# A change to a kernel

A Trainium2 kernel in raw Bass. Each change is traced through the code before it is run; then its result is given, and at the end why.

## The inputs

From the reference program:

~~~python
kernel_name = 'mk_recurrent_d2_jaxref_r8_15bdc5'
~~~

The reference program's inputs, by name, type and shape:

~~~text
L0_attn_x: float32 [2, 1024, 256]
L0_attn_time_maa_x: float32 [1, 1, 256]
L0_attn_time_maa_w: float32 [1, 1, 256]
L0_attn_time_maa_k: float32 [1, 1, 256]
L0_attn_time_maa_v: float32 [1, 1, 256]
L0_attn_time_maa_r: float32 [1, 1, 256]
L0_attn_time_maa_g: float32 [1, 1, 256]
L0_attn_time_maa_w1: float32 [256, 160]
L0_attn_time_maa_w2: float32 [5, 32, 256]
L0_attn_time_decay: float32 [1, 1, 256]
L0_attn_time_decay_w1: float32 [256, 64]
L0_attn_time_decay_w2: float32 [64, 256]
L0_attn_time_faaaa: float32 [4, 64]
L0_attn_W_r: float32 [256, 256]
L0_attn_W_k: float32 [256, 256]
L0_attn_W_v: float32 [256, 256]
L0_attn_W_g: float32 [256, 256]
L0_attn_W_o: float32 [256, 256]
L0_attn_ln_gamma: float32 [256]
L0_attn_ln_beta: float32 [256]
L0_ffn_w_gate: float32 [256, 1024]
L0_ffn_w_up: float32 [256, 1024]
L0_ffn_w_down: float32 [1024, 256]
L1_attn_w_in: float32 [1024, 256]
L1_attn_w_param: float32 [1032, 256]
L1_attn_w_out: float32 [256, 512]
L1_ffn_w_gate: float32 [1024, 256]
L1_ffn_w_up: float32 [1024, 256]
L1_ffn_w_down: float32 [256, 1024]
~~~

## The kernel

This version passes the check below. Parts that the changes do not touch are left out, as marked.

~~~python
from contextlib import ExitStack
import concourse.bass as bass
from concourse import mybir
F32 = mybir.dt.float32
BF16 = mybir.dt.bfloat16
I8 = mybir.dt.int8
ALU = mybir.AluOpType
ACT = mybir.ActivationFunctionType
AX = mybir.AxisListType
P = 128
TOKENS, BATCH, C = 2048, 2, 256
T = 256
NT = TOKENS // T
NQ = T // P
CH = C // P
HEADS, HD = 4, 64
DMIX, NMIX, DDEC = 32, 5, 64
HID = 1024
# ... lines 19 to 28 left out
VEC = {n: i for i, n in enumerate(["maa_x", "maa_w", "maa_k", "maa_v", "maa_r", "maa_g", "decay", "bonus", "gamma", "beta"])}
FEAT = {"w": 0, "k": 1, "v": 2, "r": 3, "g": 4}
FILLS = [["xT", "mix_w", "dw", "k", "L0", "k0T", "p3g", "F0"],
         ["p0g", "mix_k", "p1g", "mix_g", "L1", "kv", "p3u", "yT"],
         ["p0u", "mix_r", "p1u", "r", "g", "p2g", "Y0", "s0"],
         ["a", "mix_v", "w", "v", "p2u", "Y1"],
         ["xT1", "csum", "C1", "bt0", "sc1", "ys1", "n1u", "n3u"],
         ["dt", "B0", "res0", "bt1", "sc3", "n0g", "n2g", "s1"],
         ["X0", "B1", "res1", "sc0", "st", "n0u", "n2u", "F1"],
         ["X1", "C0", "csT", "sc2", "ys0", "n1g", "n3g"]]
BANKS = len(FILLS)
RING = BANKS // 2
BANK = {n: b for b, names in enumerate(FILLS) for n in names}
NTH = {n: i + 1 for names in FILLS for i, n in enumerate(names)}
PER = [len(names) for names in FILLS]
LAST_FILLS = ["xT1", "dt", "X0", "X1", "csum", "B0", "B1", "C0", "C1", "n0g", "n0u", "n1g", "n1u", "res0", "res1",
# ... lines 45 to 54 stand in the diff
class Tile:
    def __init__(self, reg, off=0, first=False, last=False):
        self.reg, self.off, self.first, self.last = reg, off, first, last
    def count(self, per, n):
        return n + per * self.off if self.reg is None else self.reg * per + (n + per * self.off)
    def place(self, name):
        if self.last:
            i = LAST_FILLS.index(name)
            return i % BANKS, FILLED_BEFORE[i % BANKS] + i // BANKS + 1
        if self.first:
            return FIRST[name]
        b = BANK[name]
        return b, self.count(PER[b], NTH[name] + EXTRA[b])
    def at(self):
        return self.off if self.reg is None else self.reg + self.off
    def next(self):
        return Tile(self.reg, self.off + 1)
def build_block(nc, A):
    with ExitStack() as ctx:
        def sb(name, shape, dt=F32):
            return ctx.enter_context(nc.sbuf_tensor(name, shape, dt))
        def sem(name):
            return ctx.enter_context(nc.semaphore(name))
        W = {n: sb("sb_" + n, list(A[n].shape)) for n in A
             if n not in ("x", "out", "cs_dram", "x_dram", "w_mix2b", "w_dec2")}
        low = sb("sb_mix2b_dec2", [P, C])
        W["w_mix2b"], W["w_dec2"] = low[0:DMIX, :], low[DDEC:P, :]
        vec = W["vecs"]
# ... lines 83 to 85 left out
        before = sb("before", [P, P])
        head_reset = sb("head_reset", [P, NQ * SH])
        keep = sb("keep", [P, NT + 1])
        half_neg = sb("half_neg", [P, 8])
# ... lines 90 to 112 left out
        head_var = sb("head_var", [P, NQ * HEADS])
# ... lines 114 to 130 left out
        cs_col = sb("cs_col", [P, NQ * SCH])
        to_end = sb("to_end", [P, NQ * SCH])
        chunk_dec = sb("chunk_dec", [P, SCH])
        sp = [sb(f"sp{i}", [P, NQ * SH]) for i in range(4)]
        S1 = sb("S1", [P, SCH, SD])
        gate = sb("gate", [P, SH // 2, T])
        thB = [sb(f"thB{i}", [P, 512]) for i in range(2)]
        thFB = sb("thFB", [P, NQ * C])
        hidB = sb("hidB", [P, 8, T])
        Xnat = gate[:, :, :].rearrange("p a b -> p (a b)").rearrange("p (q n) -> p q n", q=NQ)
        Brow, Xrow = (hidB[:, 4 * i:4 * i + 4, :].rearrange("p a b -> p (a b)").rearrange(
            "p (q c d) -> p q c d", q=NQ, c=SCH) for i in range(2))
        xn1 = habs[:, 0:2, :]
        psum = ctx.enter_context(nc.psum_tensor("psum", [P, BANKS, 512], F32))
        def ps(t, name):
            return psum[:, t.place(name)[0], :]
# ... lines 147 to 153 stand in the diff
        pool_step = sem("pool_step")
        act_step = sem("act_step")
        dve_step = sem("dve_step")
        passed = sem("passed")
        carry_ready = sem("carry_ready")
        xn_ready = sem("xn_ready")
        xn1_ready = sem("xn1_ready")
        xxx_ready = sem("xxx_ready")
        a_ready = sem("a_ready")
        mix_ready = sem("mix_ready")
        g_tanh = sem("g_tanh")
        lev_ready = sem("lev_ready")
        lev_done = sem("lev_done")
        lev_taken = sem("lev_taken")
        sums_ready = sem("sums_ready")
# ... lines 169 to 220 left out
        def wait_freed(eng, t, name):
            b, n = t.place(name)
            eng.wait_ge(freed[b], n + 1)
        def free(ins, t, name):
            ins.then_inc(freed[t.place(name)[0]], 1)
        def flat(t):
            return t[:, :, :].rearrange("p a b -> p (a b)")
        def block_decay(s):
            return dec[:, BLOCKS[s]:BLOCKS[s] + CH * T // s]
        cs_dram, x_dram = A["cs_dram"], A["x_dram"]
        def rounds(eng, one):
            one(Tile(None, 0, first=True), None)
            with eng.Fori(1, NT) as it:
                one(Tile(it), Tile(it, -1))
            one(None, Tile(None, NT - 1, last=True))
        @block.sync
        def _(sp_):
            def load(names, group):
# ... lines 239 to 244 stand in the diff
                sp_.wait_ge(s, value)
                sp_.sem_inc(passed, 1)
            def one(a, b, last=False):
                if a:
                    wait(xn_ready, a.count(1, 1))
                    sp_.dma_start(X[:, :, :], tokens("x", a.at() * T if last else a.next().at() * T)).then_inc(x_loaded, 16)
                    wait(x1_saved, a.count(1, 1))
                    if b:
                        wait(xn1_ready, b.count(1, 1))
                    sp_.dma_start(x1[:, :, :], tokens("x", a.at() * T)).then_inc(x1_loaded, 16)
                if b:
                    wait_freed(sp_, b, "X1")
                    sp_.sem_inc(passed, 1)
                    wait(X_rows, b.count(16, 16))
                    sp_.dma_start(x_dram.rearrange("(q p n) -> p q n", q=NQ, p=P), Xnat).then_inc(X_stored, 16)
                    wait_freed(sp_, b, "csum")
                    sp_.sem_inc(passed, 1)
                    wait(cs_loaded, b.count(64, 16))
                    sp_.dma_start(cs_dram.rearrange("(q p h) -> p q h", q=NQ, p=P), cs_nat[:, :, :]).then_inc(cs_stored, 16)
                    wait(cs_stored, b.count(16, 32))
                    sp_.dma_start(cs16[:, :], cs_dram.rearrange("(c p) -> c p", p=P)).then_inc(cs_loaded, 16)
                    sp_.dma_start(flat(cs_row), cs_dram.partition_broadcast(P)).then_inc(cs_loaded, 16)
                    n = SEQ_T * SH
                    for q in range(NQ):
                        sp_.dma_start(cs_half[64 * q:64 * q + 64, :],
                                      cs_dram[q * n:(q + 1) * n].partition_broadcast(64)).then_inc(cs_loaded, 16)
                    wait(X_stored, b.count(16, 32))
                    sp_.dma_start(Xrow.rearrange("p q c d -> p (q c) d"),
                                  x_dram.rearrange("(c p d) -> p c d", p=P, d=SD)).then_inc(X_rows, 16)
                    wait(out_ready, b.count(1, 2))
                    sp_.dma_start(tokens("out", b.at() * T), thFB[:, :].rearrange("p (q c) -> p q c", q=NQ)).then_inc(
                        out_stored, 16)
            for s in (X_rows, X_stored, cs_stored, cs_loaded, out_stored):
                sp_.sem_inc(s, 16)
            for s in (x1_saved, out_ready):
# ... lines 280 to 292 stand in the diff
            one(None, Tile(None, NT - 1, last=True))
            sp_.wait_ge(out_stored, 16 * (NT + 1))
        @block.gpsimd
        def _(pool):
            steps = Steps(pool, pool_step)
            def did(ins):
                steps.did(ins)
                steps.after()
            g = nc.gpsimd
            did(g.memset(ident[:, :], 0.0))
            did(g.affine_select(out=ident[:, :], in_=ident[:, :], compare_op=ALU.not_equal, fill=1.0, base=0,
                                pattern=[[-1, P]], channel_multiplier=1))
            did(g.memset(half_neg[:, :], -0.5))
            g.memset(rstd[:, :], 1.0).then_inc(const_ready, 1)
            def rsqrt(count, out=rstd, var=var_eps, n=NQ):
                pool.wait_ge(var_ready, count)
                g.tensor_tensor(out[:, :], var[:, :], half_neg[:, 0:n], ALU.pow).then_inc(rstd_ready, 1)
            pool.wait_ge(const_ready, 2)
# ... lines 311 to 336 left out
            def one(a, b):
                if b:
                    pool.wait_ge(cs_loaded, b.count(64, 80))
                    pool.sem_inc(passed, 1)
                    g.affine_select(out=cs_row[:, :, :], in_=cs_row[:, :, :], compare_op=ALU.is_ge, fill=NEG, base=0,
                                    pattern=[[0, NQ * SCH], [1, P]], channel_multiplier=-1).then_inc(cs_masked, 1)
                if a:
                    rsqrt(a.count(3, 2))
                if b:
                    pool.wait_ge(cs_half_exp, b.count(1, 1))
                    wait_freed(pool, b, "C1")
                    g.tensor_tensor(cs_half[:, :], cs_half[:, :], BC[:, 1, :, :].rearrange("p t h -> p (t h)"),
                                    ALU.mult).then_inc(Cdec_ready, 1)
                if a:
                    rsqrt(a.count(3, 3), head_rstd, head_var, NQ * HEADS)
                    rsqrt(a.count(3, 4))
                steps.restart()
            rounds(pool, one)
        @block.scalar
        def _(act):
            steps = Steps(act, act_step)
            a_ = nc.scalar
            def ffn_tanh(t, name, buf, ready, made=None):
# ... lines 360 to 362 left out
                a_.activation(buf[:, :], ps(t, name + "g")[:, :], ACT.Tanh, scale=0.5).then_inc(ready, 1)
            def ffn_abs(t, n):
                wait_freed(act, t, f"p{n}u")
                if n >= 2:
                    act.wait_ge(beats_ready, t.count(1, 1))
                i = 2 * (n % 2)
                a_.activation(habs[:, i:i + 2, :], hid[:, 2 * n:2 * n + 2, :], ACT.Abs).then_inc(abs_ready, 1)
            def copy(t, dst, name, parts):
                wait_filled(act, t, name)
                free(a_.activation(dst, ps(t, name)[:, :].rearrange("p (h t) -> p h t", h=parts), ACT.Identity), t, name)
            def bc(t, name, which, pair):
                wait_filled(act, t, name)
                src = ps(t, name)[:, :].rearrange("p (m s t) -> p m s t", m=2, s=NQ)
                for par in range(2):
                    for s in range(NQ):
                        cols = BC[64 * s:64 * s + 64, which, :, :].rearrange("p t (m e) -> p e m t", e=2)
                        ins = a_.activation(cols[:, par, 2 * pair:2 * pair + 2, :],
                                            src[64 * par:64 * par + 64, :, s, :], ACT.Identity)
                free(ins, t, name)
            def x_copy(t, q):
                act.wait_ge(X_stored, t.count(16, 16))
                wait_filled(act, t, f"X{q}")
                free(a_.activation(Xnat[:, q, :], ps(t, f"X{q}")[:, :], ACT.Identity), t, f"X{q}")
            def xnT_copy(t):
                wait_filled(act, t, "xT")
                free(a_.activation(xnT[:, :, 1:T + 1], ps(t, "xT")[:, :].rearrange("p (h t) -> p h t", h=CH),
                                   ACT.Identity), t, "xT")
            def one(a, b):
                def res_tanhs(n):
                    wait_filled(act, b, f"res{n}")
                    a_.activation(gate[:, 2 * n:2 * n + 2, :].rearrange("p a b -> p (a b)"), ps(b, f"res{n}")[:, :],
                                  ACT.Tanh, scale=0.5).then_inc(res_tanh, 1)
                def L_exps(s):
                    act.wait_ge(cs_masked, b.count(1, 1))
                    for n in range(s * SCH, (s + 1) * SCH):
                        ins = a_.activation(cs_row[:, n, :], cs_row[:, n, :], ACT.Exp, bias=cs_col[:, n:n + 1])
                    ins.then_inc(L_exp, 1)
                def rank_tanh():
                    wait_filled(act, a, "a")
                    a_.activation(aT[:, :], ps(a, "a")[:, 0:T], ACT.Tanh).then_inc(a_ready, 1)
                    free(a_.activation(aT4, ps(a, "a")[0:DMIX, T:2 * T], ACT.Tanh), a, "a")
                def x1_kept():
                    act.wait_ge(x1_ready, b.count(1, 1))
                    act.wait_ge(out_ready, b.count(1, 1))
                    a_.activation(flat(x1_prev), flat(x1), ACT.Identity).then_inc(x1_saved, 1)
                def softplus():
                    wait_filled(act, b, "dt")
                    steps.did(a_.activation(sp[0][:, :], ps(b, "dt")[:, 0:NQ * SH], ACT.Abs))
                    steps.after()
                    steps.did(a_.activation(sp[1][:, :], sp[0][:, :], ACT.Exp, scale=-1.0))
                    steps.after()
                    a_.activation(sp[2][:, :], sp[1][:, :], ACT.Ln, bias=1.0).then_inc(soft_ready, 1)
                def decay_tanh():
                    wait_filled(act, a, "dw")
                    free(a_.activation(decT, ps(a, "dw")[DDEC:P, 0:T], ACT.Tanh), a, "dw")
                def decay_exp():
                    wait_filled(act, a, "w")
                    for h in range(CH):
                        ins = a_.activation(dec[:, h * T:(h + 1) * T], ps(a, "w")[:, h * T:(h + 1) * T], ACT.Exp,
                                            bias=vec[:, 2 * VEC["decay"] + h:2 * VEC["decay"] + h + 1])
                    free(ins, a, "w")
                def block_decays():
                    act.wait_ge(sums_ready, a.count(1, 1))
                    a_.activation(dec[:, :], dec[:, :], ACT.Exp, scale=-1.0).then_inc(dec_ready, 1)
                def receptances():
                    wait_filled(act, a, "r")
                    a_.activation(flat(rT), ps(a, "r")[:, :], ACT.Identity)
                    for h in range(CH):
                        u0 = 2 * VEC["bonus"] + h
                        ins = a_.activation(rU[:, h, :], ps(a, "r")[:, h * T:(h + 1) * T], ACT.Identity,
                                            scale=vec[:, u0:u0 + 1])
                    free(ins, a, "r")
                def gate_tanh():
                    wait_filled(act, a, "g")
                    a_.activation(flat(gT), ps(a, "g")[:, :], ACT.Tanh, scale=0.5).then_inc(g_tanh, 1)
                def sums_exp():
                    act.wait_ge(cs_loaded, b.count(64, 80))
                    steps.did(a_.activation(chunk_dec[:, :], cs_half[:, :].rearrange("p (c w) -> p c w", w=P)[:, :, P - 1],
                                            ACT.Exp))
                    steps.after()
                    a_.activation(cs_half[:, :], cs_half[:, :], ACT.Exp).then_inc(cs_half_exp, 1)
                def others():
                    wait_filled(act, a, "L0")
                    wait_filled(act, a, "L1")
                    for e in range(2):
                        free(a_.activation(other[:, e, :, :].rearrange("p g x -> p (g x)"), lev_pair[0:64, e, 0:CH * NQ * 64],
                                           ACT.Identity), a, f"L{e}")
                def end_exp():
                    act.wait_ge(end_arg, b.count(1, 1))
                    a_.activation(to_end[:, :], to_end[:, :], ACT.Exp).then_inc(to_end_ready, 1)
                def squares():
                    act.wait_ge(yc_ready, a.count(1, 1))
                    a_.activation(flat(ysq), flat(yc), ACT.Square).then_inc(ysq_ready, 1)
                def ffn_tanh_0():
                    wait_filled(act, a, "F0")
                    a_.activation(thF[:, :], ps(a, "F0")[:, :], ACT.Tanh, scale=0.25).then_inc(thF_ready, 1)
                def out_scaled():
                    wait_filled(act, a, "yT")
                    for h in range(CH):
                        g0, b0 = 2 * VEC["gamma"] + h, 2 * VEC["beta"] + h
                        ins = a_.activation(ynT[:, h, :], ps(a, "yT")[:, h * T:(h + 1) * T], ACT.Identity,
                                            scale=vec[:, g0:g0 + 1], bias=vec[:, b0:b0 + 1])
                    free(ins, a, "yT")
# ... lines 466 to 468 left out
                def ffn_tanh_1():
                    act.wait_ge(out_stored, b.count(16, 16))
                    wait_filled(act, b, "F1")
                    a_.activation(thFB[:, :], ps(b, "F1")[:, :], ACT.Tanh, scale=0.25).then_inc(thFB_ready, 1)
                if a and b:
# ... lines 474 to 479 left out
                    ffn_abs(a, 0)
# ... lines 481 to 485 left out
                    ffn_abs(a, 1)
                    block_decays()
                    receptances()
# ... lines 489 to 493 left out
                    gate_tanh()
# ... lines 495 to 505 left out
                    copy(a, y[:, :, :], "Y0", NQ)
                    ffn_abs(a, 2)
                    ffn_abs(a, 3)
                    ffn_tanh(b, "n0", thB[0], thB_ready)
                    squares()
                    ffn_tanh(b, "n1", thB[1], thB_ready)
                    ffn_tanh_0()
                    out_scaled()
                    ffn_tanh(b, "n2", thB[0], thB_ready, "n0")
                    ffn_tanh(b, "n3", thB[1], thB_ready, "n1")
                    next_copied()
                    ffn_tanh_1()
                elif a:
                    rank_tanh()
                    ffn_tanh(a, "p0", th[0], th_ready)
                    decay_tanh()
                    ffn_tanh(a, "p1", th[1], th_ready)
                    ffn_abs(a, 0)
                    decay_exp()
                    copy(a, kT[:, :, :], "k", CH)
                    block_decays()
# ... lines 527 to 539 stand in the diff
                    out_scaled()
                    next_copied()
                else:
                    copy(b, xn1T[:, :, :], "xT1", CH)
                    x1_kept()
                    softplus()
                    x_copy(b, 0)
                    x_copy(b, 1)
                    bc(b, "B0", 0, 0)
                    bc(b, "B1", 0, 1)
                    bc(b, "C0", 1, 0)
                    bc(b, "C1", 1, 1)
                    ffn_tanh(b, "n0", thB[0], thB_ready)
                    ffn_tanh(b, "n1", thB[1], thB_ready)
                    act.wait_ge(X_stored, b.count(16, 32))
                    res_tanhs(0)
                    res_tanhs(1)
                    sums_exp()
                    end_exp()
                    L_exps(0)
                    L_exps(1)
                    ffn_tanh(b, "n2", thB[0], thB_ready, "n0")
# ... lines 562 to 569 stand in the diff
        def _(dve):
            steps = Steps(dve, dve_step)
            did, after = steps.did, steps.after
            d = nc.vector
            for t in (flat(xnT), own[:, :, :, :].rearrange("p a b c -> p (a b c)"), S[:, :, :, :].rearrange("p a b c -> p (a b c)")):
                did(d.memset(t, 0.0))
            for t in (head_reset[:, :], keep[:, :]):
                did(d.memset(t, 1.0))
            after()
            for t in (head_reset[:, :].rearrange("p (a b) -> p a b", b=SH)[:, :, 0:1],
                      keep[:, 0:NT].rearrange("p (a b) -> p a b", b=NT // BATCH)[:, :, 0:1]):
                did(d.memset(t, 0.0))
            after()
            dve.sem_inc(const_ready, 1)
            def norm_stats(src):
                for q in range(NQ):
# ... lines 586 to 600 left out
            dve.wait_ge(const_ready, 2)
# ... lines 602 to 604 left out
            dve.wait_ge(loads["vecs"], 16)
# ... lines 606 to 616 left out
            def hidden_p(t, n):
                hidden(t, f"p{n}", n, th[n % 2], th_ready, hid)
            def hidden_n(t, n):
                hidden(t, f"n{n}", n, thB[n % 2], thB_ready, hid if t.last else hidB)
            def mix_scaled(t, f):
                wait_filled(dve, t, "mix_" + f)
                for h in range(CH):
                    ins = d.scalar_tensor_tensor(out=mixed[f][:, h, :], in0=ps(t, "mix_" + f)[:, h * T:(h + 1) * T],
                                                 scalar=vcol("maa_" + f, h), in1=dxT[:, h, :],
                                                 op0=ALU.add, op1=ALU.mult)
                    if h == 0:
                        did(ins)
                free(ins, t, "mix_" + f)
            def mix_add(t, f):
                wait_freed(dve, t, "mix_" + f)
                d.tensor_tensor(mixed[f][:, :, :], mixed[f][:, :, :], xnT[:, :, 1:T + 1],
                                ALU.add).then_inc(mix_ready, 1)
# ... lines 634 to 658 left out
            def level_step(t, n):
                dve.wait_ge(lev_done, t.count(6, n + 1))
                if n == 0:
                    dve.sem_inc(passed, 1)
                    taken = did(d.copy_predicated(own[:, :, :, :].rearrange("p e g x -> p e (g x)"),
                                                  same[:, :].rearrange("p (e x) -> p e x", e=2), lev_pair[:, :, 0:256]))
                for ins in level_update(t, LEVELS[n]):
                    did(ins)
                if n == 0:
                    after(taken)
                level_take(n, 256 if n == 0 else 0).then_inc(lev_ready, 1)
            def last_update(t):
                wait_filled(dve, t, "L0")
                wait_filled(dve, t, "L1")
# ... lines 673 to 675 left out
            def sparse_compare(t, m, i):
                if i == 0:
                    dve.wait_ge(abs_ready, t.count(4, 2 * m + 2))
                first, count = (0, 3, 5)[i], 3 - i
                did(d.tensor_tensor(beats[:, first:first + count, :], habs[:, i:i + 1, :].to_broadcast([P, count, T]),
# ... lines 681 to 686 left out
            def sparse_sums():
                did(d.tensor_tensor(wins[:, 0:2, :], b3[:, :, 0, :], b3[:, :, 1, :], ALU.add))
                did(d.tensor_tensor(wins[:, 2:4, :], beats[:, 1:3, :], beats[:, 3:5, :], ALU.add))
# ... lines 690 to 694 left out
            def sparse_count():
                sparse_sums()
# ... lines 697 to 706 left out
            def differences(t):
                wait_freed(dve, t, "xT")
# ... lines 709 to 716 left out
            def one(a, b):
# ... lines 718 to 724 left out
                def next_stats():
                    dve.wait_ge(x_loaded, a.count(16, 32))
                    norm_stats(X)
# ... lines 728 to 731 left out
                def gate_0():
                    dve.wait_ge(g_tanh, a.count(1, 1))
                    free(d.scalar_tensor_tensor(out=flat(gT), in0=flat(gT), scalar=1.0, in1=ps(a, "g")[:, :],
                                                op0=ALU.add, op1=ALU.mult), a, "g")
                def states_0():
                    wait_filled(dve, a, "kv")
                    kv = ps(a, "kv")[:, :].rearrange("p (q h c) -> p q h c", q=NQ, h=CH)
                    for q in range(NQ):
                        if q:
                            after()
                        for h in range(CH):
                            whole = BLOCKS[128] + h * NQ + q
                            for par in range(2):
                                r, cols = slice(64 * par, 64 * par + 64), slice(64 * par, 64 * par + 64)
                                ins = d.scalar_tensor_tensor(out=S[r, q + 1, h, cols], in0=S[r, q, h, cols],
                                                             scalar=dec[r, whole:whole + 1], in1=kv[r, q, h, cols],
# ... lines 748 to 750 left out
                    free(ins, a, "kv")
                y3, yc3, ysq3 = (flat(t).rearrange("p (n d) -> p n d", d=HD) for t in (y, yc, ysq))
                def centred():
                    wait_freed(dve, a, "Y0")
                    wait_filled(dve, a, "Y1")
                    free(d.tensor_tensor(flat(y), flat(y), ps(a, "Y1"), ALU.add), a, "Y1")
                    wait_freed(dve, a, "Y1")
# ... lines 758 to 763 left out
                def variances():
# ... lines 765 to 767 left out
                    d.tensor_scalar(head_var[:, :], gsum[:, :], 1.0 / HD, GN_EPS, ALU.mult, ALU.add).then_inc(var_ready, 1)
# ... lines 769 to 776 left out
                def out_gated():
                    wait_freed(dve, a, "yT")
                    d.tensor_tensor(flat(ygT), flat(ynT), flat(gT), ALU.mult).then_inc(yg_ready, 1)
                def residual_0():
                    wait_filled(dve, a, "s0")
                    wait_freed(dve, a, "F0")
                    free(d.tensor_tensor(thF[:, :], thF[:, :], ps(a, "s0")[:, :], ALU.mult), a, "s0")
                    wait_freed(dve, a, "s0")
# ... lines 785 to 858 left out
                if a and b:
                    state_kept()
                    hidden_p(a, 0)
                    mix_scaled(a, "w")
                    mix_add(a, "w")
                    mix_scaled(a, "k")
                    prefixes()
                    mix_scaled(a, "r")
                    mix_add(a, "k")
                    mix_scaled(a, "v")
                    mix_add(a, "r")
                    hidden_p(a, 1)
                    sums()
                    mix_add(a, "v")
                    decay_sums(a)
                    mix_scaled(a, "g")
                    mix_add(a, "g")
                    dve.wait_ge(dec_ready, a.count(1, 1))
                    level_step(a, 0)
                    next_stats()
                    level_step(a, 1)
                    sparse_compare(a, 0, 0)
                    level_step(a, 2)
                    sparse_compare(a, 0, 1)
                    sparse_compare(a, 0, 2)
                    level_step(a, 3)
                    sparse_sums()
                    level_step(a, 4)
                    sparse_rest()
                    level_step(a, 5)
                    gate_0()
# ... lines 890 to 894 left out
                    hidden_p(a, 2)
# ... lines 896 to 898 left out
                    hidden_p(a, 3)
# ... lines 900 to 903 left out
                    gated_1()
                    sparse_select(1)
                    centred()
                    hidden_n(b, 0)
                    variances()
                    hidden_n(b, 1)
                    out_normed()
                    next_normed()
                    ffn_gate_0()
                    out_gated()
                    hidden_n(b, 2)
                    residual_0()
                    hidden_n(b, 3)
                    normed_1()
                    differences(a.next())
# ... lines 919 to 937 stand in the diff
                    sparse_compare(a, 0, 0)
                    level_step(a, 1)
# ... lines 940 to 961 stand in the diff
                    ffn_gate_0()
                    out_gated()
                    residual_0()
                    differences(a.next())
                    normed_1()
                else:
                    prefixes()
                    sums()
                    hidden_n(b, 0)
                    hidden_n(b, 1)
                    res_gate(0)
                    res_gate(1)
                    end_args()
                    B_decayed()
                    decayed_scores(0)
# ... lines 977 to 983 left out
            differences(Tile(None, 0, first=True))
            rounds(dve, one)
        @block.tensor
        def _(pe):
# ... lines 988 to 1004 left out
            def packed(n, width):
                return lambda h, c, w: W[n][:, h * width + c:h * width + c + w]
            def halves_of(t):
                return lambda h: t[:, h, :]
            def hidden_pair(t, name, w, pair, x):
                weights_first(t, name, packed(w, HID), CH, [2 * pair * P, (2 * pair + 1) * P], x)
            def project_p(t, n, suffix):
                hidden_pair(t, f"p{n}{suffix}", {"g": "f_gate", "u": "f_up"}[suffix], n, lambda h: xnT[:, h, 1:T + 1])
            def ffn_p(t, n):
                project_p(t, n, "g")
                project_p(t, n, "u")
# ... lines 1016 to 1018 left out
            def ffn_down(t, name, w, units):
                project(t, name, [(q * C, P, [units[:, m, q * P:(q + 1) * P] for m in range(8)],
                                   [W[w][:, m * C:(m + 1) * C] for m in range(8)]) for q in range(NQ)])
# ... lines 1022 to 1031 left out
            def mix_four(t):
                for f in "wkrv":
                    open_bank(t, "mix_" + f)
                for h in range(CH):
                    for f in "wkrv":
                        r = slice(32 * FEAT[f], 32 * FEAT[f] + 32)
                        ins = t_.matmul(ps(t, "mix_" + f)[:, h * T:(h + 1) * T], W["w_mix2a"][r, h * P:(h + 1) * P],
# ... lines 1039 to 1041 left out
            def mix_g(t):
                project(t, "mix_g", [(h * T, P, [W["w_mix2b"][:, h * P:(h + 1) * P]], [aT4]) for h in range(CH)])
            def proj(t, f):
                i = "rkvgo".index(f)
                weights_first(t, f, lambda h, c, w: W["w_rkvgo"][:, i * 2 * C + h * C + c:i * 2 * C + h * C + c + w],
# ... lines 1047 to 1058 left out
            def level_first(t):
                open_bank(t, "L0")
                open_bank(t, "L1")
# ... lines 1062 to 1079 left out
            def y_products(t):
                open_bank(t, "Y0")
                open_bank(t, "Y1")
                for q in range(NQ):
                    for h in range(CH):
                        n = q * C + h * P
                        t_.matmul(ps(t, "Y1")[:, n:n + P], rT[:, h, q * P:(q + 1) * P], S[:, q, h, :],
                                  start=(n == 0), stop=False, skip_group_check=True)
                lo, hi = slice(0, 64), slice(64, P)
                for q in range(NQ):
                    for hd in range(HEADS):
                        e, g, c = hd % 2, (hd // 2) * NQ + q, slice(hd * HD, hd * HD + HD)
                        out = slice(q * C + hd * HD, q * C + hd * HD + HD)
                        t_.matmul(ps(t, "Y0")[lo, out], own[lo, e, g, :], v[lo, q, c], start=True, stop=True,
                                  skip_group_check=True)
                        last_1 = t_.matmul(ps(t, "Y1")[hi, out], own[hi, e, g, :], v[hi, q, c], start=False, stop=True,
                                           skip_group_check=True)
                        last_0 = t_.matmul(ps(t, "Y0")[hi, out], other[:, e, g, :], v[lo, q, c], start=True, stop=True,
                                           skip_group_check=True)
                close_bank(last_0, t, "Y0")
                close_bank(last_1, t, "Y1")
            def tokens_first(w, width, q, col):
                return (col, P, [xn1T[:, h, q * P:(q + 1) * P] for h in range(CH)],
                        [W[w][:, h * width:(h + 1) * width] for h in range(CH)])
# ... lines 1104 to 1136 left out
                            r = half_rows(s)
                            cd = cs_half[r, c * P:(c + 1) * P].rearrange("p (n e) -> p e n", e=2)
                            ins[s] = t_.matmul(y_out(t, s, c, par), S1[r, c, :], cd[:, par, :], start=False, stop=True,
                                               skip_group_check=True)
                for s in range(NQ):
                    close_bank(ins[s], t, f"ys{s}")
            def loaded(first, group, count):
                if first:
                    pe.wait_ge(loads[group], 16 * count)
            def one(a, b):
                first_a, first_b = not b, a and b and (a.reg is not None)
                def rank_mix():
                    pe.wait_ge(xxx_ready, a.count(1, 1))
                    loaded(first_a, "mix", 3)
                    w1 = packed("w_mix1", NMIX * DMIX)
                    project(a, "a", [(0, P, [w1(h, 0, P) for h in range(CH)], [xxxT[:, h, :] for h in range(CH)]),
# ... lines 1153 to 1159 stand in the diff
                    mix_four(a)
                def decay_in():
                    loaded(first_a, "proj", 3)
                    pe.wait_ge(mix_ready, a.count(5, 1))
                    project(a, "dw", [(0, DDEC, [W["w_dec1"][:, h * DDEC:(h + 1) * DDEC] for h in range(CH)],
                                       [mixed["w"][:, h, :] for h in range(CH)])], first_row=DDEC)
                def decay_out():
                    wait_freed(pe, a, "dw")
                    project(a, "w", [(h * T, P, [W["w_dec2"][:, h * P:(h + 1) * P]], [decT]) for h in range(CH)])
# ... lines 1169 to 1177 stand in the diff
                    pe.wait_ge(mix_ready, a.count(5, 4))
                    project(a, "v", [(q * C, P, [mixed["v"][:, h, q * P:(q + 1) * P] for h in range(CH)],
                                      [W["w_rkvgo"][:, 4 * C + h * C:4 * C + (h + 1) * C] for h in range(CH)])
                                     for q in range(NQ)])
                def gate_in():
                    pe.wait_ge(mix_ready, a.count(5, 5))
                    proj(a, "g")
                def first_levels():
                    wait_freed(pe, a, "k")
                    wait_freed(pe, a, "r")
                    level_first(a)
                def keys_turned():
                    pe.wait_ge(k0_ready, a.count(1, 1))
                    open_bank(a, "k0T")
                    for q in range(NQ):
                        for h in range(CH):
# ... lines 1194 to 1196 left out
                def chunk_states():
# ... lines 1198 to 1200 left out
                    project(a, "kv", [(q * C + h * P, P, [k0n[:, q, h * P:(h + 1) * P]], [v[:, q, h * P:(h + 1) * P]])
                                      for q in range(NQ) for h in range(CH)])
                def outputs():
                    wait_freed(pe, a, "kv")
                    wait_freed(pe, a, "L0")
                    wait_freed(pe, a, "L1")
                    pe.wait_ge(q0_ready, a.count(1, 1))
                    y_products(a)
                def down_0():
                    loaded(first_a, "down0", 1)
                    pe.wait_ge(sparse_ready, a.count(2, 2))
                    ffn_down(a, "F0", "f_down", hid)
                def out_turned():
                    pe.wait_ge(yn_ready, a.count(1, 1))
                    transposes(a, "yT", y)
                def out_0():
                    pe.wait_ge(yg_ready, a.count(1, 1))
                    project(a, "s0", [(q * C, P, [ygT[:, h, q * P:(q + 1) * P] for h in range(CH)],
                                       [W["w_rkvgo"][:, 8 * C + h * C:8 * C + (h + 1) * C] for h in range(CH)])
                                      for q in range(NQ)])
                def next_turned():
                    pe.wait_ge(xn_ready, a.count(1, 2))
                    transposes(a.next(), "xT", xn)
# ... lines 1224 to 1226 left out
                def steps_and_X0():
                    loaded(first_b, "ssd", 6)
# ... lines 1229 to 1271 left out
                def across():
# ... lines 1273 to 1276 left out
                    loaded(first_b, "ffn1", 3)
                def out_1():
                    wait_freed(pe, b, "ys0")
                    wait_freed(pe, b, "ys1")
                    project(b, "s1", [(q * C, P, [gate[:, m, q * P:(q + 1) * P] for m in range(SH // 2)],
                                       [W["w_sout"][:, m * C:(m + 1) * C] for m in range(SH // 2)])
                                      for q in range(NQ)])
                if a and b:
                    gates_0()
                    turned_1()
                    rank_mix()
                    steps_and_X0()
                    mixes()
                    X1()
                    decay_in()
                    ffn_p(a, 1)
# ... lines 1293 to 1298 stand in the diff
                    ssd_proj(b, "B0", "w_B", 0)
                    ssd_proj(b, "B1", "w_B", 1)
                    level(a, 1)
                    ssd_proj(b, "C0", "w_C", 0)
                    level(a, 2)
                    ssd_proj(b, "C1", "w_C", 1)
                    level(a, 3)
                    gate_in()
                    level(a, 4)
                    ssd_proj(b, "res0", "w_res", 0)
                    level(a, 5)
                    ssd_proj(b, "res1", "w_res", 1)
                    level_last(a)
                    project_p(a, 2, "g")
                    keys_turned()
                    turned_sums()
                    turned_B()
                    project_p(a, 2, "u")
                    chunk_states()
                    project_p(a, 3, "g")
                    scores(0)
                    project_p(a, 3, "u")
                    scores(1)
                    states()
                    outputs()
                    within()
                    across()
                    ffn_n(b, 0)
                    ffn_n(b, 1)
                    down_0()
                    out_turned()
                    ffn_n(b, 2)
                    out_0()
                    ffn_n(b, 3)
                    next_turned()
# ... lines 1334 to 1350 stand in the diff
                    project_p(a, 2, "u")
                    level(a, 3)
                    project_p(a, 3, "g")
# ... lines 1354 to 1359 stand in the diff
                    outputs()
                    down_0()
                    out_turned()
                    out_0()
                    next_turned()
                else:
                    turned_1()
                    steps_and_X0()
                    X1()
                    carries()
                    for name, w in (("B", "w_B"), ("C", "w_C")):
                        for half in range(2):
                            ssd_proj(b, f"{name}{half}", w, half)
                    ffn_n(b, 0)
                    ffn_n(b, 1)
# ... lines 1375 to 1389 left out
            pe.wait_ge(const_ready, 2)
            pe.wait_ge(xn_ready, 1)
            transposes(Tile(None, 0, first=True), "xT", xn)
            rounds(pe, one)
# ... lines 1394 to 1397 left out
def _layout(np, v):
    pre = "L0_attn_"
    vecs = np.stack([v[pre + n].reshape(C) for n in
                     ("time_maa_x", "time_maa_w", "time_maa_k", "time_maa_v", "time_maa_r", "time_maa_g",
                      "time_decay", "time_faaaa", "ln_gamma", "ln_beta")])
    out = {"x": v[pre + "x"].reshape(TOKENS, C),
           "vecs": vecs.reshape(len(VEC), CH, P).transpose(2, 0, 1).reshape(P, len(VEC) * CH),
# ... lines 1405 to 1410 left out
    def units(w):
        return w.reshape(C, 2, P, 4).transpose(0, 1, 3, 2).reshape(C, HID)
    out["f_gate"] = _tiles(np, units(v["L0_ffn_w_gate"]))
    out["f_up"] = _tiles(np, units(v["L0_ffn_w_up"]))
# ... lines 1415 to 1442 left out
~~~

## The check

Each version is built for the chip and then run in the instruction-level simulator with its race detector on. The run must end, and the outputs must be finite and agree with the reference within bounds. A version can fail by a data race, a semaphore race, a deadlock, NaN or inf, wrong values, a read of memory that it has not written, or a refusal by the build. The simulator fills memory that was never written with NaN and refuses most reads of bytes that still belong to an earlier tile.

## Change 1, to the kernel above

~~~diff
--- before.py
+++ after.py
@@ -45,10 +45,10 @@
               "csT", "bt0", "bt1", "sc0", "sc2", "sc1", "sc3", "n2g", "n2u", "st", "n3g", "n3u", "ys0", "ys1", "F1",
               "s1"]
 FIRST_FILLS = [["xT", "mix_w", "dw", "k", "L0", "k0T", "F0"],
-               ["mix_k", "mix_g", "L1", "kv", "yT"],
-               ["mix_r", "r", "g", "Y0", "s0"],
-               ["a", "mix_v", "w", "v", "Y1"],
-               ["p0g", "p2g"], ["p0u", "p2u"], ["p1g", "p3g"], ["p1u", "p3u"]]
+               ["mix_k", "L1", "kv", "yT"],
+               ["mix_r", "r", "Y0", "s0"],
+               ["a", "mix_v", "v", "Y1"],
+               ["p0g", "p2g", "g"], ["p0u", "w", "p2u"], ["p1g", "mix_g", "p3g"], ["p1u", "p3u"]]
 FIRST = {n: (b, i + 1) for b, names in enumerate(FIRST_FILLS) for i, n in enumerate(names)}
 EXTRA = [len(names) - (PER[b] if b < RING else 0) for b, names in enumerate(FIRST_FILLS)]
 FILLED_BEFORE = [EXTRA[b] + (NT * PER[b] + (b == BANK["xT"]) if b < RING else (NT - 1) * PER[b]) for b in range(BANKS)]
@@ -147,7 +147,7 @@
         lev_pair = psum[:, BANK["L0"]:BANK["L0"] + 2, :]
         filled = [sem(f"filled{b}") for b in range(BANKS)]
         freed = [sem(f"freed{b}") for b in range(BANKS)]
-        loads = {g: sem("loads_" + g) for g in ("vecs", "ffn0", "mix", "proj", "down0", "ssd", "ffn1")}
+        loads = {g: sem("loads_" + g) for g in ("vecs", "ffn0", "ffn0_rest", "mix", "proj", "down0", "ssd", "ffn1")}
         x_loaded = sem("x_loaded")
         const_ready = sem("const_ready")
         masks_ready = sem("masks_ready")
@@ -239,6 +239,10 @@
                 for n in names:
                     dst = W[n] if n in ("w_mix2b", "w_dec2") else W[n][:, :]
                     sp_.dma_start(dst, A[n]).then_inc(loads[group], 16)
+            def ffn_units(first, end, group):
+                for n in ("f_gate", "f_up"):
+                    sp_.dma_start(W[n].rearrange("p (h c) -> p h c", h=CH)[:, :, first:end],
+                                  A[n].rearrange("p (h c) -> p h c", h=CH)[:, :, first:end]).then_inc(loads[group], 16)
             def tokens(name, first):
                 return A[name][bass.ds(first, T), :].rearrange("(q p) c -> p q c", p=P)
             def wait(s, value):
@@ -280,13 +284,14 @@
                 sp_.sem_inc(s, 1)
             sp_.dma_start(X[:, :, :], tokens("x", 0)).then_inc(x_loaded, 16)
             load(["vecs"], "vecs")
+            ffn_units(0, 2 * P, "ffn0")
             load(["w_mix1", "w_mix2a", "w_mix2b"], "mix")
-            load(["f_gate", "f_up"], "ffn0")
             load(["w_dec1", "w_dec2", "w_rkvgo"], "proj")
+            ffn_units(2 * P, HID, "ffn0_rest")
             load(["f_down"], "down0")
+            one(Tile(None, 0, first=True), None)
             load(["w_dt", "w_X", "w_B", "w_C", "w_res", "w_sout"], "ssd")
             load(["n_gate", "n_up", "n_down"], "ffn1")
-            one(Tile(None, 0, first=True), None)
             with sp_.Fori(1, NT - 1) as it:
                 one(Tile(it), Tile(it, -1))
             one(Tile(None, NT - 1), Tile(None, NT - 2), last=True)
@@ -527,13 +532,13 @@
                     receptances()
                     copy(a, v[:, :, :], "v", NQ)
                     ffn_abs(a, 1)
-                    gate_tanh()
                     ffn_tanh(a, "p2", th[0], th_ready, "p0")
                     ffn_tanh(a, "p3", th[1], th_ready, "p1")
                     ffn_abs(a, 2)
+                    ffn_abs(a, 3)
                     others()
-                    ffn_abs(a, 3)
                     copy(a, k0n[:, :, :], "k0T", NQ)
+                    gate_tanh()
                     copy(a, y[:, :, :], "Y0", NQ)
                     squares()
                     ffn_tanh_0()
@@ -562,8 +567,9 @@
                     ffn_tanh(b, "n3", thB[1], thB_ready, "n1")
                     ffn_tanh_1()
                 steps.restart()
+            act.wait_ge(const_ready, 2)
+            a_.activation(head_var[:, :], half_neg[:, :], ACT.Identity)
             act.wait_ge(loads["vecs"], 16)
-            act.wait_ge(const_ready, 2)
             xnT_copy(Tile(None, 0, first=True))
             rounds(act, one)
         @block.vector
@@ -919,19 +925,18 @@
                     result()
                 elif a:
                     state_kept()
-                    hidden_p(a, 0)
                     mix_scaled(a, "w")
                     mix_add(a, "w")
                     mix_scaled(a, "k")
                     mix_add(a, "k")
+                    hidden_p(a, 0)
                     mix_scaled(a, "r")
                     mix_add(a, "r")
                     mix_scaled(a, "v")
                     mix_add(a, "v")
                     decay_sums(a)
                     hidden_p(a, 1)
-                    mix_scaled(a, "g")
-                    mix_add(a, "g")
+                    next_stats()
                     dve.wait_ge(masks_ready, 1)
                     dve.wait_ge(dec_ready, a.count(1, 1))
                     level_step(a, 0)
@@ -940,22 +945,23 @@
                     sparse_compare(a, 0, 1)
                     sparse_compare(a, 0, 2)
                     level_step(a, 2)
-                    gate_0()
-                    sparse_sums()
+                    mix_scaled(a, "g")
+                    mix_add(a, "g")
                     level_step(a, 3)
                     hidden_p(a, 2)
                     level_step(a, 4)
+                    sparse_sums()
+                    hidden_p(a, 3)
+                    level_step(a, 5)
                     sparse_rest()
-                    level_step(a, 5)
-                    hidden_p(a, 3)
                     last_update(a)
                     sparse_select(0)
                     compare(1)
                     states_0()
                     sparse_count()
                     sparse_select(1)
-                    next_stats()
                     centred()
+                    gate_0()
                     variances()
                     out_normed()
                     next_normed()
@@ -1153,7 +1159,6 @@
                                      (T, DMIX, [w1(h, P, DMIX) for h in range(CH)], [xxxT[:, h, :] for h in range(CH)])])
                 def gates_0():
                     wait_freed(pe, a, "xT")
-                    loaded(first_a, "ffn0", 2)
                     ffn_p(a, 0)
                 def mixes():
                     pe.wait_ge(a_ready, a.count(1, 1))
@@ -1169,9 +1174,10 @@
                 def keys():
                     pe.wait_ge(mix_ready, a.count(5, 2))
                     proj(a, "k")
-                def receptances():
+                def gate_mix():
                     wait_freed(pe, a, "a")
                     mix_g(a)
+                def receptances():
                     pe.wait_ge(mix_ready, a.count(5, 3))
                     proj(a, "r")
                 def values():
@@ -1293,6 +1299,7 @@
                     carries()
                     decay_out()
                     keys()
+                    gate_mix()
                     receptances()
                     values()
                     first_levels()
@@ -1334,17 +1341,22 @@
                     out_1()
                     ffn_1(b, hidB)
                 elif a:
+                    wait_freed(pe, a, "xT")
+                    pe.wait_ge(loads["ffn0"], 32)
+                    project_p(a, 0, "g")
                     rank_mix()
-                    gates_0()
+                    project_p(a, 0, "u")
                     mixes()
-                    ffn_p(a, 1)
                     decay_in()
+                    pe.wait_ge(loads["ffn0_rest"], 32)
+                    project_p(a, 1, "g")
                     decay_out()
+                    project_p(a, 1, "u")
                     keys()
                     receptances()
                     values()
                     first_levels()
-                    gate_in()
+                    gate_mix()
                     level(a, 1)
                     project_p(a, 2, "g")
                     level(a, 2)
@@ -1354,6 +1366,7 @@
                     level(a, 4)
                     project_p(a, 3, "u")
                     level(a, 5)
+                    gate_in()
                     level_last(a)
                     keys_turned()
                     chunk_states()
~~~

### Trace

1. Hunks in order.
 - `FIRST_FILLS`: first-tile bank and fill number of `mix_g`, `g`, `w`; `EXTRA` and `FILLED_BEFORE` follow.
 - `loads`: new semaphore `ffn0_rest`.
 - `ffn_units`: column-sliced DMAs of `f_gate`, `f_up`.
 - Sync: load order; first `one(...)` ahead of the `ssd` and `ffn1` loads.
 - ACT, first tile: `gate_tanh` later, `ffn_abs(a, 3)` before `others`.
 - ACT preface: new activation `half_neg` to `head_var`; wait order.
 - DVE, first tile: `hidden_p(0)`, `next_stats`, g mix, `sparse_sums`, `sparse_rest`, `hidden_p(3)`, `gate_0` moved.
 - PE: `ffn0` wait removed from `gates_0`; `gate_mix` split off `receptances`; first-tile order changed.

2. Does the PE fill each bank in list order in the first tile? PE order: xT, p0g, a, p0u, mix_w/k/r/v, dw, p1g, w, p1u, k, r, v, L0/L1, mix_g, p2g, p2u, p3g, p3u, g, k0T, kv, Y0/Y1, F0, yT, s0.
 - Bank 0: xT, mix_w, dw, k, L0, k0T, F0. Bank 1: mix_k, L1, kv, yT. Bank 2: mix_r, r, Y0, s0. Bank 3: a, mix_v, v, Y1.
 - Bank 4: p0g, p2g, g. Bank 5: p0u, w, p2u. Bank 6: p1g, mix_g, p3g. Bank 7: p1u, p3u.
 All agree with `FIRST_FILLS`.

3. Do later numbers continue? `PER` = 8, 8, 8, 6, 8, 8, 8, 7. `EXTRA` = -1, -4, -4, -2, 3, 3, 3, 2. The next `xT` uses `Tile(None, 1)`: 8 + 1 - 1 = 8, right after F0 at 7. At it=1, bank 1's first name is 8 + 1 - 4 = 5, after 4 fills. Bank 4, b = tile 0: NTH + 3, so xT1 is fill 4, after g. In the middle, it=4, bank 4 starts at 3*8 + 4 = 28, after 3 + 24. Last: bank 4 has `FILLED_BEFORE` = 3 + 7*8 = 59, equal to the fills through it=7. Bank 0 has -1 + 64 + 1 = 64, with the extra xT. Consistent.

4. Weights. `project_p(a, 0, ...)` reads columns h*1024 + 0..255. `ffn_units(0, 2 * P, "ffn0")` writes c in 0..255 for both h. The rest covers 256..1023. Two DMAs per group give 32, and the PE waits `loads["ffn0"], 32` and `loads["ffn0_rest"], 32` before p0 and p1. p2 and p3 follow on the same queue. The steady loop's `gates_0` runs later on that queue, and its removed wait was conditional on `first_a`, false there. The concurrent rest-load and p0 reads touch disjoint bytes. Partition stays dim 0. `W[n].rearrange` is called on the tensor itself rather than on a slice; the language's own example writes `tensor.rearrange`, so this is a small residual risk only.

5. Sync order. The first `one` waits `xn_ready` >= 1, which the DVE preface gives from X, issued earlier. It waits `x1_saved` >= 1, satisfied by the earlier `sp_.sem_inc(s, 1)`. Then `ssd` and `ffn1` are issued, and their readers wait on their group counts. The X overwrite follows xn's production as before. No cycle.

6. Can the early first-tile order lock? The PE runs p0g after xT is freed, then a after `xxx_ready`. ACT does `rank_tanh` and tanh p0. DVE does mixes w and k, then `hidden_p(0)`, needing p0g, p0u and tanh p0. The w fill in bank 5 needs p0u freed: that `hidden_p(0)`, which needs nothing from w. ACT's tanh p1 needs p1g, issued before w. `ffn_abs(0)` needs p0u freed, then `decay_exp` needs w. DVE `decay_sums` follows and releases `block_decays`; `receptances` frees r and `first_levels` proceeds. `hidden_p(1)` needs p1u, issued right after w, and frees p1g for mix_g. Closed.

7. Middle section. DVE steps 0, 1, 2 need `lev_done` 1, 2, 3, from `first_levels` and PE levels 1 and 2. mix_g is issued before level 1, so DVE's `mix_scaled(a, "g")` after step 2 finds it. p2g needs p0g freed, p2u needs w freed by ACT: both earlier. p3g in bank 6 needs mix_g freed; DVE does that before step 3 without needing p3g. `hidden_p(2)` needs p2u, before level 3. `hidden_p(3)` needs p3u, issued before level 5, and bank 7's p1u is free. `gate_in` needs `mix_ready` 5 and p2g freed, both before step 4. `mix_ready` still counts w, k, r, v, g in order.

8. Could ACT stall DVE? Tanh p2 and p3 come before `ffn_abs(a, 2)`, which waits for `beats_ready`. Its increment is in left-out lines, in the compare or sum helpers. Even if it sits in `sparse_rest`, DVE reaches that after step 5 with nothing owed by ACT past tanh p3. Then `ffn_abs(3)` needs p3u freed by `hidden_p(3)`, already passed. `others` follows and frees L0/L1 for k0T and kv. `compare(1)` waits `abs_ready` 4, met. No cycle.

9. Gate. `gate_tanh` reads bank 4 after g fills, and `gate_0` waits `g_tanh`, so the two readers do not meet in the bank. `centred` waits for Y0 freed, whose ACT copy follows `gate_tanh`. `out_gated` reads gT after `gate_0` on DVE. The Trainium skill warns that the pipeline drain makes no same-engine read-after-write safe. Here later DVE work increments `var_ready`, the pool answers, and `out_normed` and the freed-yT wait follow, so a semaphore chain through a later DVE completion sits between.

10. `next_stats` earlier: `x_loaded` >= 32 needs only step 5's DMA. `var_ready` order stays 2 (stats), 3 (`variances`), 4; the pool's three `rsqrt` calls keep that order. The steady loop also takes `next_stats` around the level steps.

11. New activation: `head_var` is [128, 2*4] and `half_neg` [128, 8], fp32 SBUF, legal on ACT. `half_neg` is complete before the pool's `const_ready` increment, and ACT waits for 2. The DVE overwrite in `variances` comes after many ACT increments on that strict FIFO queue. `vecs` is still awaited before use.

12. Does a late mix_g read something overwritten? It reads `aT4`, `w_mix2b`, `dxT` and `xnT`. `differences(a.next())` and `next_copied()` rewrite the last two only at the end. Allocation of `dxT`, `aT4`, `mixed` is left out, so aliasing with scratch cannot be settled. No printed line shows it. In the steady loop `gate_mix` then `receptances` issue exactly the old sequence.

13. Weighing: no fault follows from printed lines. The riskiest new access is the p1g read of the split weights, closed by `pe.wait_ge(loads["ffn0_rest"], 32)`; next is mix_g in bank 6, closed by the p1g free in `hidden_p(1)`. Hidden aliasing and the direct `rearrange` remain. The forecast is a pass.

Verdict before the run: it passes the check (chance of passing: 82 in 100).

### Result

The version passed the check.

## Why change 1 passed

A near version deadlocked:

~~~text
DeadlockException: Deadlock detected!
simulate(): machine quiescent with 12 timeline(s) still parked — deadlock:
  Core 0: PE waits for ACT, ACT waits for PE.
  The program has branches, so an instruction said to be still to come may never run.
  Core 0: PE is stuck at I-1662 (EventSemaphore, just before kernel.py:1092): freed2 (Sem110) is 3 and must be >= 4. ACT I-412 (Activation, kernel.py:377) would add 1, but ACT is stuck at it; 14 more instructions would add to it.
[cut]
~~~

From that version to this one:

~~~diff
--- before.py
+++ after.py
@@ -47,7 +47,7 @@
 FIRST_FILLS = [["xT", "mix_w", "dw", "k", "L0", "k0T", "F0"],
                ["mix_k", "L1", "kv", "yT"],
-               ["mix_r", "r", "g", "Y0", "s0"],
+               ["mix_r", "r", "Y0", "s0"],
                ["a", "mix_v", "v", "Y1"],
-               ["p0g", "p2g"], ["p0u", "w", "p2u"], ["p1g", "mix_g", "p3g"], ["p1u", "p3u"]]
+               ["p0g", "p2g", "g"], ["p0u", "w", "p2u"], ["p1g", "mix_g", "p3g"], ["p1u", "p3u"]]
 FIRST = {n: (b, i + 1) for b, names in enumerate(FIRST_FILLS) for i, n in enumerate(names)}
 EXTRA = [len(names) - (PER[b] if b < RING else 0) for b, names in enumerate(FIRST_FILLS)]
~~~

The easiest place to break is the bank that holds `g` in the first tile, because `gate_0()` now comes after `centred()`. `centred` begins with `wait_freed(dve, a, "Y0")`, so `g` is released only after Y0 has been filled and copied out. Y0's fill must therefore not need `g` released.

The lines `["mix_r", "r", "Y0", "s0"]` and `["p0g", "p2g", "g"]` ensure this. Y0 is fill 3 of bank 2 and follows `r`, which ACT's `receptances` frees. `g` is fill 3 of bank 4 and follows `p2g`, and bank 4's next fill is xT1 of the next round.

The near version has `["mix_r", "r", "g", "Y0", "s0"]`, which makes Y0 fill 4. PE is stuck with `freed2` at 3 where it needs 4. That fits an initial one plus the releases of `mix_r` and `r`, with `g` missing. ACT I-412 is likely the Y0 copy, waiting for PE's fill. DVE is likely held in `centred`, ahead of the `gate_0` that would give the missing increment. The message names only PE and ACT, so DVE's part comes from the code. The deciding rule is that a bank is refilled only after its previous fill is freed; `open_bank` is left out, but PE's wait for `freed2` of 4 before fill 4 agrees with it.

On a chip. No chip run of this version is shown, and a pass in the simulator leaves that open.

The trace in hindsight. The forecast was right. Step 2 decided most: its bank lists and PE fill order recount correctly, as do step 3's 8, 5, 4, 28, 59 and 64. Step 9 noted that `centred` waits for Y0 freed, but added only that ACT's copy of Y0 follows `gate_tanh`. It never asked whether Y0's own fill needs `g` freed, the near version's cycle; the bank lists of step 2 answer that without saying so. Step 8 rested on the left-out increment of `beats_ready`, and step 12 on left-out allocations. The pass settles for the checker the `rearrange` doubt of step 4 and the aliasing doubt of step 12.

To carry over. When a change delays the instruction that frees a PSUM bank, find every wait ahead of it on its engine, and check that no fill behind those waits is the next fill of the same bank.
